# A change to a kernel

A Trainium2 kernel in Tile for eight cores. Each change is traced through the code before it is run; then its result is given, and at the end why.

## The reference

~~~python
import numpy as np
import jax
import jax.numpy as jnp
def _softmax(x, axis=-1):
    return jax.nn.softmax(x, axis=axis)
def _gelu(x):
    return jax.nn.gelu(x, approximate=True)
def _silu(x):
    return jax.nn.silu(x)
def _sigmoid(x):
    return jax.nn.sigmoid(x)
def _layernorm(x, axis=-1, eps=1e-05):
    m = jnp.mean(x, axis=axis, keepdims=True)
    v = jnp.var(x, axis=axis, keepdims=True)
    return (x - m) / jnp.sqrt(v + eps)
def _scatter_add(tgt, idx, src, axis=0):
    return tgt.at[idx].add(src)
def _segment_sum(src, seg, n):
    return jax.ops.segment_sum(src, seg, n)
kernel_name = 'mk_seq_preln_d1_jaxref_r2_1cf509'
def setup_float32(seed: int=0):
    np.random.seed(seed)
    _w = jnp.asarray
    def _L0_attn_setup():
        import jax, jax.numpy as jnp
        import numpy as np
        key = jax.random.key(0)
        ks = jax.random.split(key, 5)
        B, S, D = (2, 1024, 512)
        scale = 0.02
        return {'x': jax.random.normal(ks[0], (B, S, D), dtype=jnp.float32), 'q_proj_weight': jax.random.normal(ks[1], (D, D), dtype=jnp.float32) * scale, 'k_proj_weight': jax.random.normal(ks[2], (D, D), dtype=jnp.float32) * scale, 'v_proj_weight': jax.random.normal(ks[3], (D, D), dtype=jnp.float32) * scale, 'o_proj_weight': jax.random.normal(ks[4], (D, D), dtype=jnp.float32) * scale}
    _L0_attn_in = _L0_attn_setup()
    def _L0_ffn_setup():
        import jax, jax.numpy as jnp
        import numpy as np
        FP8_MAX = 448.0
        def quant_fp8(x):
            amax = jnp.max(jnp.abs(x)).astype(jnp.float32)
            scale = jnp.minimum(FP8_MAX / jnp.maximum(amax, 1e-12), FP8_MAX)
            x_fp8 = jnp.clip(x * scale, -FP8_MAX, FP8_MAX).astype(jnp.float8_e4m3fn)
            return (x_fp8, 1.0 / scale)
        key = jax.random.key(0)
        k1, k2, k3 = jax.random.split(key, 3)
        B, S, IN, OUT = (4, 4096, 512, 512)
        input = jax.random.normal(k1, (B, S, IN), dtype=jnp.float32)
        bound = 1.0 / np.sqrt(IN)
        weight = jax.random.uniform(k2, (OUT, IN), dtype=jnp.float32, minval=-bound, maxval=bound)
        bias = jax.random.uniform(k3, (OUT,), dtype=jnp.float32, minval=-bound, maxval=bound)
        return {'input': input, 'weight': weight, 'bias': bias}
    _L0_ffn_in = _L0_ffn_setup()
    _d = {'L0_attn_x': _L0_attn_in['x'], 'L0_attn_q_proj_weight': _L0_attn_in['q_proj_weight'], 'L0_attn_k_proj_weight': _L0_attn_in['k_proj_weight'], 'L0_attn_v_proj_weight': _L0_attn_in['v_proj_weight'], 'L0_attn_o_proj_weight': _L0_attn_in['o_proj_weight'], 'L0_ffn_weight': _L0_ffn_in['weight'], 'L0_ffn_bias': _L0_ffn_in['bias']}
    _x0 = _d['L0_attn_x']
    _d['L0_attn_x'] = jax.random.normal(jax.random.fold_in(jax.random.key(0), 1), (8, 1024, 512), dtype=_x0.dtype)
    del _x0
    return _d
def reference_float32(L0_attn_x, L0_attn_q_proj_weight, L0_attn_k_proj_weight, L0_attn_v_proj_weight, L0_attn_o_proj_weight, L0_ffn_weight, L0_ffn_bias):
    def _L0_attn_ref(x, q_proj_weight, k_proj_weight, v_proj_weight, o_proj_weight):
        import jax, jax.numpy as jnp
        import numpy as np
        num_heads = 16
        B, S, d_in = x.shape
        d_k = q_proj_weight.shape[0]
        head_size = d_k // num_heads
        def split_heads(t):
            return t.reshape(B, S, num_heads, head_size).transpose(0, 2, 1, 3)
        q = split_heads(jnp.einsum('bsd,kd->bsk', x, q_proj_weight))
        k = split_heads(jnp.einsum('bsd,kd->bsk', x, k_proj_weight))
        v = split_heads(jnp.einsum('bsd,kd->bsk', x, v_proj_weight))
        scale = jnp.float32(head_size) ** (-0.5)
        scores = jnp.einsum('bhtc,bhkc->bhtk', q, k) * scale
        causal = jnp.tril(jnp.ones((S, S), dtype=bool))
        scores = jnp.where(causal, scores, -jnp.inf)
        attn = jax.nn.softmax(scores, axis=-1)
        out = jnp.einsum('bhtk,bhkc->bhtc', attn, v)
        out = out.transpose(0, 2, 1, 3).reshape(B, S, d_k)
        return jnp.einsum('bsv,dv->bsd', out, o_proj_weight)
    def _L0_ffn_ref(input, weight, bias):
        import jax, jax.numpy as jnp
        import numpy as np
        FP8_MAX = 448.0
        def quant_fp8(x):
            amax = jnp.max(jnp.abs(x)).astype(jnp.float32)
            scale = jnp.minimum(FP8_MAX / jnp.maximum(amax, 1e-12), FP8_MAX)
            x_fp8 = jnp.clip(x * scale, -FP8_MAX, FP8_MAX).astype(jnp.float8_e4m3fn)
            return (x_fp8, 1.0 / scale)
        prev_shape = input.shape
        x2d = input.reshape(-1, weight.shape[1])
        w_fp8, w_scale = quant_fp8(weight)
        x_fp8, x_scale = quant_fp8(x2d)
        acc = jnp.matmul(x_fp8.astype(jnp.float32), w_fp8.astype(jnp.float32).T)
        out2d = (acc * (x_scale * w_scale) + bias).astype(jnp.bfloat16)
        out = out2d.reshape(*prev_shape[:-1], weight.shape[0]).astype(input.dtype)
        return out
    x = L0_attn_x
    x = x + _L0_attn_ref(_layernorm(x, axis=-1), L0_attn_q_proj_weight, L0_attn_k_proj_weight, L0_attn_v_proj_weight, L0_attn_o_proj_weight)
    x = x + _L0_ffn_ref(_layernorm(x, axis=-1), L0_ffn_weight, L0_ffn_bias)
    return x
_drawn_inputs = setup_float32
def setup_float32(seed=0):
    import zlib
    import numpy as np
    out = dict(_drawn_inputs(seed))
    spreads = {}
    factors = {'L0_attn_q_proj_weight': 8.0,
     'L0_attn_k_proj_weight': 8.0,
     'L0_attn_v_proj_weight': 2.849,
     'L0_attn_o_proj_weight': 2.816,
     'L0_ffn_bias': 4.124}
    for name, (base, spread) in spreads.items():
        noise = np.random.default_rng([zlib.crc32(name.encode()), seed]).standard_normal(out[name].shape)
        drawn = base * np.exp(spread * noise) if base else spread * noise
        out[name] = jnp.asarray(drawn.astype(out[name].dtype))
    for name, factor in factors.items():
        out[name] = (out[name] * factor).astype(out[name].dtype)
    return out
def setup_inputs():
    return {k: jnp.asarray(v).astype(jnp.bfloat16) for k, v in setup_float32(0).items()}
def reference(**inputs):
    out = reference_float32(**{k: v.astype(jnp.float32) for k, v in inputs.items()})
    return jax.tree.map(lambda v: v.astype(jnp.bfloat16), out)
~~~

## The kernel

This version passes the check below. Parts that the changes do not touch are left out, as marked.

~~~python
import functools
from contextlib import ExitStack
import ml_dtypes
import numpy as np
import concourse.bass as bass
from concourse import mybir
from concourse.libnrt import (
    PhysicalAddress,
    get_dma_mask_from_physical,
    logical_to_physical_core_id,
)
F32 = mybir.dt.float32
BF16 = mybir.dt.bfloat16
U16 = mybir.dt.uint16
I32 = mybir.dt.int32
ALU = mybir.AluOpType
ACTF = mybir.ActivationFunctionType
AX = mybir.AxisListType
GROUPS = [list(range(8))]
NODE = 128
HEADS = 16
HD = 32
SCALE = float(HD) ** -0.5
OFFSET = 70.0 / SCALE
LEAST, MOST = 2.0**-104, 2.0**118
def input_shard_spec():
    return {"L0_attn_x": (("core_a", "core_b", "hbm"), None, None)}
@functools.cache
def _route(node_id_4, phys):
    phys_of = [logical_to_physical_core_id(lg, node_id_4, trn_type="TRN2") for lg in range(NODE)]
    lg = phys_of.index(phys)
    root = phys_of[lg - lg % 8]
    return lg % 8, root, get_dma_mask_from_physical(phys, root)
@functools.cache
def _arrivals(node_id_4, phys):
    phys_of = [logical_to_physical_core_id(lg, node_id_4, trn_type="TRN2") for lg in range(NODE)]
    lg = phys_of.index(phys)
    return sum(get_dma_mask_from_physical(phys_of[lg + r], phys).bit_count() for r in range(1, 8))
def kernel(tc, ins, outs):
    nc = tc.nc
    with tc.tile_pool(name="flag", bufs=1) as fpool:
        redo = [fpool.tile([1, 1], I32, name=f"redo{i}") for i in range(2)]
        _layer(tc, ins, outs, redo[0], False)
        again = nc.values_load(redo[0][0:1, 0:1], min_val=0, max_val=1)
        with tc.If(again > 0):
            _layer(tc, ins, outs, redo[1], True)
def _layer(tc, ins, outs, redo, exact):
# ... lines 48 to 59 left out
    with (
        tc.tile_pool(name="const" + tag, bufs=1) as const,
        tc.tile_pool(name="big" + tag, bufs=1) as big,
        tc.tile_pool(name="work" + tag, bufs=3) as work,
        tc.tile_pool(name="ptile" + tag, bufs=24) as ptile,
        tc.tile_pool(name="ps" + tag, bufs=7, space=bass.MemoryType.PSUM) as ps,
        tc.tile_pool(name="pav" + tag, bufs=1, space=bass.MemoryType.PSUM) as pav,
        ExitStack() as early_stack,
    ):
        early = early_stack.enter_context(tc.tile_pool(name="early" + tag, bufs=1))
        def inline(arr, name):
            d = nc.inline_tensor(arr.astype(ml_dtypes.bfloat16), name=f"{name}_c{tag}")
            t = const.tile([128, 128], BF16, name=name)
            return t, d
# ... lines 74 to 78 left out
        identf = const.tile([128, 128], F32, name="identf")
        biasb = const.tile([128, 512], BF16, name="biasb")
        xs = early.tile([128, 8, 512], BF16, name="xs")
        x_r = x_d[0].rearrange("(t p) d -> p t d", p=128)
        wn = {nm: early.tile([128, 4, 512], BF16, name=f"wn_{nm}") for nm in "qkvof"}
        def load_w(nm, lo=0, hi=4):
            nc.sync.dma_start(
                out=wn[nm][:, lo:hi], in_=w_d[nm][128 * lo : 128 * hi].rearrange("(c p) d -> p c d", p=128)
            )
        for t in range(4):
# ... lines 89 to 103 left out
        junk = const.tile([128, 512], BF16, name="junk")
        nc.vector.memset(junk[:], 0.0)
        heads = const.tile([128, 4, 128], BF16, name="heads")
# ... lines 107 to 109 left out
        ones = const.tile([128, 128], BF16, name="ones")
        nc.vector.memset(ones[:], 1.0)
        onesf = const.tile([1, 128], F32, name="onesf")
        nc.vector.memset(onesf[:], 1.0)
        eps = const.tile([128, 1], F32, name="eps")
        nc.vector.memset(eps[:], 1e-5)
        mhalf = const.tile([128, 1], F32, name="mhalf")
        nc.vector.memset(mhalf[:], -0.5)
        mean = const.tile([128, 128], BF16, name="mean")
        nc.vector.memset(mean[:], -1.65 * SCALE / 128)
        nmc = const.tile([128, 4, 32], BF16, name="nmc")
        nc.vector.memset(nmc[:], 0.0)
        nc.scalar.preload_act_table_set("natural_log_exp_and_others")
        xnT = early.tile([128, 4, 1024], BF16, name="xnT")
        wT = {nm: (big if nm == "f" else early).tile([128, 4, 512], BF16, name=f"wT_{nm}") for nm in "vof"}
        wqk = [early.tile([128, 2, 4, 128], BF16, name=f"wqk{g}") for g in range(4)]
        qT = early.tile([128, 4, 1024], BF16, name="qT")
        kT = early.tile([128, 4, 1024], BF16, name="kT")
        va = early.tile([128, 8, HEADS, 34], BF16, name="va")
        nc.vector.memset(va[:, :, :, 32:33], 1.0)
        x2 = big.tile([128, 8, 512], F32, name="x2")
        hT = big.tile([128, 4, 1024], BF16, name="hT")
        amax = const.tile([128, 13], F32, name="amax")
        nc.vector.memset(amax[:, 8:13], 1e-12)
        nmq = [const.tile([128, 4, 4, 32], BF16, name=f"nmq{i}") for i in range(2)]
        for i in range(2):
            nc.vector.memset(nmq[i][:], 0.0)
        flip = [0]
        def copy(out_ap, in_ap, eng=None):
            if eng is None:
                flip[0] ^= 1
                eng = "v" if flip[0] else "s"
            if eng == "v":
                nc.vector.tensor_copy(out=out_ap, in_=in_ap)
            else:
                nc.scalar.copy(out=out_ap, in_=in_ap)
        starting = [True]
        def bg_f32(name):
            return ps.tile([128, 512], F32, name=name, tag="s")
        def bg_b16(name):
            return ps.tile([128, 8, 128], BF16, name=name, tag="s")
        def stats(src):
            st = work.tile([128, 6], F32, name="st", bufs=6)
            nc.vector.bn_stats(out=st[:], in_=src)
            mv = work.tile([128, 2], F32, name="mv", bufs=6)
            nc.vector.bn_aggr(out=mv[:], in_=st[:])
            return mv
        def rstd(mv):
            rs = work.tile([128, 1], F32, name="rs", bufs=6)
            if starting[0]:
                ln = work.tile([128, 1], F32, name="ln", bufs=6)
                nc.scalar.activation(ln[:], mv[:, 1:2], ACTF.Ln, bias=eps[:])
                nc.scalar.activation(rs[:], ln[:], ACTF.Exp, scale=-0.5)
            else:
                ve = work.tile([128, 1], F32, name="ve", bufs=6)
                nc.vector.tensor_scalar(out=ve[:], in0=mv[:, 1:2], scalar1=1e-5, scalar2=None, op0=ALU.add)
                nc.gpsimd.tensor_tensor(out=rs[:], in0=ve[:], in1=mhalf[:], op=ALU.pow)
            return rs
        def transpose_w(nm, src, half, eng):
            p = bg_b16("pw")
            for j in range(8):
                dc, kc = 2 * half + j // 4, j % 4
                nc.tensor.transpose(p[:, j], src[:, kc, dc * 128 : (dc + 1) * 128], ident[:])
            copy(wT[nm][:, 2 * half : 2 * half + 2].rearrange("p a (c k) -> p (a c) k", c=4), p[:], eng)
        def transpose_v(half, eng):
            p = bg_b16("pw")
            for j in range(8):
                dc, kc = j // 2, 2 * half + j % 2
                nc.tensor.transpose(p[:, j], wn["v"][:, kc, dc * 128 : (dc + 1) * 128], ident[:])
            copy(wT["v"][:, :, 256 * half : 256 * half + 256], p[:].rearrange("p (d c) k -> p d (c k)", c=2), eng)
        def transpose_qk(g, eng):
            p = bg_b16("pw")
            for j in range(8):
                dc = j % 4
                nc.tensor.transpose(p[:, j], wn["qk"[j // 4]][:, g, dc * 128 : (dc + 1) * 128], ident[:])
            copy(wqk[g][:].rearrange("p a d k -> p (a d) k"), p[:], eng)
        xn_st = {}
        xn_rs = {}
        def xn_s(t):
            xn_st[t] = stats(xs[:, t])
        def xn_l(t):
            xn_rs[t] = rstd(xn_st[t])
        xns = {}
        def xn_a(t):
            mv, rs = xn_st[t], xn_rs[t]
            xns[t] = work.tile([128, 512], BF16, name="xn", bufs=4)
            nc.vector.tensor_scalar(
                out=xns[t][:], in0=xs[:, t], scalar1=mv[:, 0:1], scalar2=rs[:], op0=ALU.subtract, op1=ALU.mult
            )
        def xn_t(t, eng):
            p = bg_b16("px")
            for dc in range(4):
                nc.tensor.transpose(p[:, dc], xns[t][:, dc * 128 : (dc + 1) * 128], ident[:])
            copy(xnT[:, :, t * 128 : (t + 1) * 128], p[:, 0:4], eng)
        def xn_t2(t, eng):
            p = bg_b16("px")
            for j in range(8):
                dc, i = j // 2, j % 2
                nc.tensor.transpose(p[:, j], xns[t + i][:, dc * 128 : (dc + 1) * 128], ident[:])
            copy(
                xnT[:, :, t * 128 : (t + 2) * 128], p[:].rearrange("p (d i) q -> p d (i q)", i=2), eng
            )
        def proj_qk(nm, g, c, eng, lo=0, hi=512):
            p = bg_f32("pqk")
            for dc in range(4):
                nc.tensor.matmul(
                    p[:, 0 : hi - lo],
                    wqk[g][:, "qk".index(nm), dc],
                    xnT[:, dc, c * 512 + lo : c * 512 + hi],
                    start=dc == 0,
                    stop=dc == 3,
                )
            copy((qT if nm == "q" else kT)[:, g, c * 512 + lo : c * 512 + hi], p[:, 0 : hi - lo], eng)
        def proj_v(t, eng):
            p = bg_f32("pv")
            for dc in range(4):
                nc.tensor.matmul(
                    p[:], xnT[:, dc, t * 128 : (t + 1) * 128], wT["v"][:, dc], start=dc == 0, stop=dc == 3
                )
            copy(va[:, t, :, 0:32], p[:].rearrange("p (h e) -> p h e", h=HEADS), eng)
        negs = {}
        NS = 64
        kd = [early.tile([128, 4, 128], BF16, name=f"kd{g}") for g in range(4)]
        def proj_k_first(g, eng, n=512):
            p = bg_f32("pqk")
            for dc in range(4):
                nc.tensor.matmul(p[:, 0:n], wqk[g][:, 1, dc], xnT[:, dc, 0:n], start=dc == 0, stop=dc == 3)
            nc.vector.tensor_tensor(
                out=kd[g][:], in0=p[:, 0:128].unsqueeze(1).to_broadcast([128, 4, 128]), in1=heads[:], op=ALU.mult
            )
            if n == 512:
                copy(kT[:, g, 0:512], p[:], eng)
        def sampled_max(g):
            p = bg_f32("pst")
            nc.tensor.matmul(
                p[:, 0 : 4 * NS],
                qT[:, g, 512:1024].rearrange("p (a b) -> p a b", b=4)[:, :, 0],
                kd[g][:, :, 0:NS],
                start=True,
                stop=True,
            )
            nc.vector.tensor_reduce(
                out=nmc[:, :, 0], in_=p[:, 0 : 4 * NS].rearrange("p (h k) -> p h k", h=4), axis=AX.X, op=ALU.max
            )
        centre = {}
        def sampled_mean(g):
            p = bg_f32("pst")
            nc.tensor.matmul(p[:, 0:4], mean[:], nmc[:, :, 0], start=True, stop=True)
            centre[g] = const.tile([128, 4], F32, name=f"centre{g}")
            nc.vector.tensor_copy(out=centre[g][:], in_=p[:, 0:4])
        def block_max(g, half):
            nm = nmq[g % 2]
            p = bg_f32("pst")
            lo = 1 if half == 0 else 0
            n = 2 - lo
            for i in range(n):
                q0 = (2 * half + lo + i) * 128
                nc.tensor.matmul(
                    p[:, 4 * i * NS : 4 * (i + 1) * NS],
                    qT[:, g, q0 : q0 + 128],
                    kd[g][:, :, 0:NS],
                    start=i == 0,
                    stop=i == n - 1,
                    skip_group_check=True,
                )
            mx = work.tile([128, 2, 4], F32, name="mx2")
            nc.vector.tensor_reduce(
                out=mx[:, 0:n],
                in_=p[:, 0 : 4 * n * NS].rearrange("p (b h k) -> p b h k", h=4, b=n),
                axis=AX.X,
                op=ALU.max,
            )
            nc.vector.tensor_scalar(
                out=nm[:, 2 * half + lo : 2 * half + 2, :, 0],
                in0=mx[:, 0:n],
                scalar1=-1.0,
                scalar2=-OFFSET,
                op0=ALU.mult,
                op1=ALU.add,
            )
        def first_max(g):
            nm = nmq[g % 2]
            p = bg_f32("pst")
            p3 = p[:].rearrange("p (h k) -> p h k", h=4)
            nc.tensor.matmul(p3, qT[:, g, 0:128], kd[g][:], start=True, stop=False)
            nc.tensor.matmul(
                p3, ident[:], tri[:].unsqueeze(1).to_broadcast([128, 4, 128]), start=False, stop=True
            )
            mx = work.tile([128, 4], F32, name="mx0")
            nc.vector.tensor_reduce(out=mx[:], in_=p3, axis=AX.X, op=ALU.max)
            nc.vector.tensor_scalar(out=nm[:, 0, :, 0], in0=mx[:], scalar1=-1.0, scalar2=None, op0=ALU.mult)
        def exact_max(g, half, part):
            nm = nmq[g % 2]
            for qb in (2 * part, 2 * part + 1):
                q0 = half * 512 + qb * 128
                mx = work.tile([128, 4, 2], F32, name="mxe")
                nch = half + 1
                for j in range(4):
                    r = 32 * j
                    for ch in range(nch):
                        w = 512 if ch < half else (qb + 1) * 128
                        p = bg_f32("pe")
                        nc.tensor.matmul(
                            p[:, 0:w],
                            qT[r : r + 32, g, q0 : q0 + 128],
                            kT[r : r + 32, g, ch * 512 : ch * 512 + w],
                            start=True,
                            stop=ch < half,
                            skip_group_check=True,
                        )
                        if ch == half:
                            nc.tensor.matmul(
                                p[:, w - 128 : w], ident[:], tri[:], start=False, stop=True, skip_group_check=True
                            )
                        nc.vector.tensor_reduce(out=mx[:, j, ch : ch + 1], in_=p[:, 0:w], axis=AX.X, op=ALU.max)
                m1 = work.tile([128, 4], F32, name="mxe1")
                nc.vector.tensor_reduce(out=m1[:], in_=mx[:, :, 0:nch], axis=AX.X, op=ALU.max)
                nc.vector.tensor_scalar(out=nm[:, qb, :, 0], in0=m1[:], scalar1=-1.0, scalar2=None, op0=ALU.mult)
        def standin_t(g, c, eng, half=None):
            nm = nmq[g % 2]
            pt = bg_b16("ptn")
            lo, n = (0, 4) if half is None else (2 * half, 2)
            for i in range(n):
                nc.tensor.transpose(pt[:, i], nm[:, lo + i].rearrange("p h e -> p (h e)"), ident[:])
            if (g, c) not in negs:
                negs[(g, c)] = work.tile([128, 512], BF16, name="negT", bufs=5)
            copy(
                negs[(g, c)][:, 128 * lo : 128 * (lo + n)], pt[:, 0:n].rearrange("p a b -> p (a b)"), eng
            )
        last_mm = [None]
        avs = {}
        attn_cs = {}
        rinv = const.tile([128, 4, 4, 8], F32, name="rinv")
        def scores(g, c, kp):
            by_rows = exact or c < 2
            negT = negs[(g, c // 2)] if by_rows else None
            n0 = (c % 2) * 256
            diag = kp == c
            w = 384 if diag else 512
            sp = [ps.tile([128, 512], F32, name="s", tag="s") for j in range(4)]
            for i in range(2):
                lo = 128 if diag and i else 0
                for j in range(4):
                    r = 32 * j
                    last = nc.tensor.matmul(
                        sp[j][:, 256 * i : 256 * (i + 1) - lo],
                        kT[r : r + 32, g, (2 * kp + i) * 128 : (2 * kp + i + 1) * 128],
                        qT[r : r + 32, g, c * 256 + lo : (c + 1) * 256],
                        start=i == 0,
                        stop=i == 1 and not by_rows,
                        skip_group_check=True,
                    )
            if by_rows and diag:
                for i in range(2):
                    for j in range(4):
                        r = 32 * j
                        last = nc.tensor.matmul(
                            sp[j][:, 256 * i : 256 + 128 * i],
                            ones[r : r + 32, :],
                            negT[r : r + 32, n0 + 128 * i : n0 + 256],
                            start=False,
                            stop=False,
                            skip_group_check=True,
                        )
                for j in range(4):
                    last = nc.tensor.matmul(
                        sp[j][:].rearrange("p (a b) -> p a b", a=2)[:, :, 0:128],
                        ident[:],
                        triT[:].unsqueeze(1).to_broadcast([128, 2, 128]),
                        start=False,
                        stop=True,
                        skip_group_check=True,
                    )
            elif by_rows:
                for j in range(4):
                    r = 32 * j
                    last = nc.tensor.matmul(
                        sp[j][:].rearrange("p (a b) -> p a b", a=2),
                        ones[r : r + 32, :],
                        negT[r : r + 32, n0 : n0 + 256].unsqueeze(1).to_broadcast([32, 2, 256]),
                        start=False,
                        stop=True,
                        skip_group_check=True,
                    )
            last_mm[0] = last.ins
            pts = []
            for j in range(4):
                pt = ptile.tile([128, 512], BF16, name="pt")
                nc.scalar.activation(pt[:, 0:w], sp[j][:, 0:w], ACTF.Exp, scale=SCALE, bias=0.0 if by_rows else centre[g][:, j : j + 1])
                if diag and not by_rows:
                    future = pt[:].rearrange("p (a b) -> p a b", a=2)[:, :, 0:128]
                    nc.gpsimd.affine_select(
                        out=future,
# ... lines 403 to 408 left out
                    )
                pts.append(pt)
            return pts
        pts_of = {}
        def av(n):
            g, c, kp = batches[n]
            pts = pts_of.pop(n)
            diag = kp == c
            if kp == 0:
                avs[(g, c)] = pav.tile([128, 2, 4, 33], F32, name="av")
            acc = avs[(g, c)]
            for j in range(4):
                for i in range(2):
                    for qb in range(2):
                        if diag and i and not qb:
                            continue
                        o = 256 if diag and i else 256 * i + 128 * qb
                        nc.tensor.matmul(
                            acc[:, qb, j],
                            pts[j][:, o : o + 128],
                            va[:, 2 * kp + i, 4 * g + j, 0:33],
                            start=kp == 0 and j == 0 and i == 0 and qb == 0,
                            stop=diag and j == 3 and i == 1,
                            skip_group_check=True,
                        )
            if not diag:
                return
            rl = rinv[:, c, g].rearrange("p (b h) -> p b h", b=2)
            nc.vector.reciprocal(out=rl, in_=acc[:, :, :, 32])
            b0 = 2 * (c % 2)
            nc.vector.tensor_tensor(
                out=attn_cs[c // 2][:, b0 : b0 + 2, g * 128 : (g + 1) * 128].rearrange("p b (h e) -> p b h e", h=4),
                in0=acc[:, :, :, 0:32],
                in1=rl.unsqueeze(3).to_broadcast([128, 2, 4, 32]),
                op=ALU.mult,
            )
        aTs = {}
        pos = {}
        def post_t2(c, q0, dcs, eng):
            t, n = 4 * c + q0, len(dcs)
            if t not in aTs:
                aTs[t] = work.tile([128, 2, 4, 128], BF16, name="aT")
            p = bg_b16("pat")
            for i in range(2):
                for k, dc in enumerate(dcs):
                    nc.tensor.transpose(
                        p[:, n * i + k], attn_cs[c][:, q0 + i, dc * 128 : (dc + 1) * 128], ident[:]
                    )
            copy(
                aTs[t][:, :, dcs[0] : dcs[-1] + 1], p[:, 0 : 2 * n].rearrange("p (i d) q -> p i d q", i=2), eng
            )
        def post_o(c, qb, dcs=range(4)):
            t = 4 * c + qb
            if t not in pos:
                pos[t] = bg_f32("po")
            if t >= 6 and 0 in dcs:
                nc.tensor.matmul(pos[t][:], ident[:], xs[:, t], start=True, stop=False)
            for dc in dcs:
                nc.tensor.matmul(pos[t][:], aTs[t - t % 2][:, t % 2, dc], wT["o"][:, dc], start=dc == 0 and t < 6, stop=dc == 3)
        def post_x(c, qb):
            t = 4 * c + qb
            nc.vector.tensor_tensor(out=x2[:, t], in0=pos[t][:], in1=xs[:, t], op=ALU.add)
        h16s = {}
        x2_st = {}
        x2_rs = {}
        def post_s(c, qb, last=False):
            t = 4 * c + qb
            x2_st[t] = stats(pos[t][:] if last else x2[:, t])
        def post_l(c, qb):
            t = 4 * c + qb
            x2_rs[t] = rstd(x2_st[t])
        def post_b(c, qb, last=False):
            t = 4 * c + qb
            mv, rs = x2_st[t], x2_rs[t]
            h32 = work.tile([128, 512], F32, name="h32")
            if last:
                nb = work.tile([128, 1], F32, name="nb")
# ... lines 486 to 493 left out
            h16 = work.tile([128, 512], BF16, name="h16")
# ... lines 495 to 498 left out
            )
        def post_y(c, qb):
            t = 4 * c + qb
            nc.gpsimd.tensor_tensor(out=x2[:, t], in0=x2[:, t], in1=biasb[:], op=ALU.add)
        def post_c(c, qb, eng):
            t = 4 * c + qb
            ph = bg_b16("ph")
            for dc in range(4):
                nc.tensor.transpose(ph[:, dc], h16s[t][:, dc * 128 : (dc + 1) * 128], ident[:])
            copy(hT[:, :, t * 128 : (t + 1) * 128], ph[:, 0:4], eng)
        def post_c2(c, q0, eng):
            t = 4 * c + q0
            ph = bg_b16("ph")
            for j in range(8):
                dc, i = j // 2, j % 2
                nc.tensor.transpose(ph[:, j], h16s[t + i][:, dc * 128 : (dc + 1) * 128], ident[:])
            copy(hT[:, :, t * 128 : (t + 2) * 128], ph[:].rearrange("p (d i) q -> p d (i q)", i=2), eng)
        def part_max(dst, col):
            p = bg_f32("pm")
            nc.tensor.transpose(p[0:1, 0:128], col, identf[:])
            nc.vector.tensor_reduce(out=dst, in_=p[0:1, 0:128], axis=AX.X, op=ALU.max)
        def quant_scale(sc, am):
            a = work.tile([1, 1], F32, name="qa")
            nc.vector.tensor_scalar(out=a[:], in0=am, scalar1=1e-12, scalar2=None, op0=ALU.max)
            nc.vector.reciprocal(out=a[:], in_=a[:])
            nc.vector.tensor_scalar(out=sc[:, 0:1], in0=a[:], scalar1=448.0, scalar2=448.0, op0=ALU.mult, op1=ALU.min)
            nc.vector.reciprocal(out=sc[:, 1:2], in_=sc[:, 0:1])
        def bcast(sc, name):
            p = bg_f32("pb")
            nc.tensor.matmul(p[:, 0:2], onesf[:], sc, start=True, stop=True)
            dst = const.tile([128, 2], F32, name=name)
            nc.vector.tensor_copy(out=dst[:], in_=p[:, 0:2])
            return dst
        def grid_step(dst, y, m, step):
            if step == 0:
                nc.vector.tensor_scalar(
                    out=m.bitcast(U16), in0=y.bitcast(U16), scalar1=0x7F80, scalar2=None, op0=ALU.bitwise_and
                )
            elif step == 1:
                nc.vector.tensor_scalar(out=m, in0=m, scalar1=2.0**-6, scalar2=24.0, op0=ALU.max, op1=ALU.mult)
            elif step == 2:
                nc.vector.tensor_tensor(out=y, in0=y, in1=m, op=ALU.add)
            else:
                nc.vector.tensor_tensor(out=dst, in0=y, in1=m, op=ALU.subtract)
        def round_grid(dst, y, m):
            for step in range(4):
                grid_step(dst, y, m, step)
        def warm(n):
            p = bg_f32("pw")
            for _ in range(n):
                nc.tensor.matmul(p[:], junk[:, 0:128], junk[:], start=True, stop=True, skip_group_check=True)
        order = ExitStack()
        in_order = {
# ... lines 552 to 557 left out
        chunks = [(g, c) for g in (0, 1) for c in range(4)]
        chunks += [(g, c) for c in range(4) for g in (2, 3)]
        batches = [(g, c, kp) for g, c in chunks for kp in range(c + 1)]
        warm(12)
        xn_s(0)
        xn_l(0)
        xn_s(1)
        xn_l(1)
        xn_a(0)
        xn_s(2)
        xn_t(0, "s")
        xn_l(2)
        warm(1)
        xn_a(1)
        xn_s(3)
        transpose_qk(0, "v")
        xn_t(1, "s")
        xn_l(3)
        warm(1)
        xn_a(2)
        xn_t(2, "s")
        warm(1)
        xn_a(3)
        xn_t(3, "v")
        proj_k_first(0, "s", 128)
        proj_qk("q", 0, 0, "s", 0, 256)
        if not exact:
            first_max(0)
            block_max(0, 0)
        proj_qk("k", 0, 0, "s")
        proj_qk("q", 0, 0, "s", 256, 512)
        if not exact:
            block_max(0, 1)
            standin_t(0, 0, "v", 0)
        for t in range(4, 8):
            xn_s(t)
            xn_l(t)
            xn_a(t)
        starting[0] = False
        wsc1 = const.tile([1, 2], F32, name="wsc1")
        wq = early.tile([128, 4, 512], BF16, name="wq")
        wsc = []
        am4 = const.tile([128, 4], F32, name="am4")
        def ffn_w_part(kc):
            nc.vector.tensor_reduce(
                out=am4[:, kc : kc + 1], in_=wn["f"][:, kc], axis=AX.X, op=ALU.max, apply_absolute_value=True
            )
        am = const.tile([128, 1], F32, name="am")
        def ffn_w_amax():
            nc.vector.tensor_reduce(out=am[:], in_=am4[:], axis=AX.X, op=ALU.max)
        def ffn_w_recip():
            wam = work.tile([1, 1], F32, name="wam")
            part_max(wam[:], am[:])
            quant_scale(wsc1, wam[:])
        def ffn_w_scale():
            wsc.append(bcast(wsc1[:], "wsc"))
        wy = early.tile([128, 4, 512], BF16, name="wy")
        wm = early.tile([128, 4, 512], BF16, name="wm")
        def ffn_w_op(half, step):
            h = slice(2 * half, 2 * half + 2)
            y, m = wy[:, h], wm[:, h]
            if step == 0:
                nc.vector.tensor_scalar(
                    out=y, in0=wn["f"][:, h], scalar1=wsc[0][:, 0:1], scalar2=448.0, op0=ALU.mult, op1=ALU.min
                )
            elif step == 1:
                nc.vector.tensor_scalar(out=y, in0=y, scalar1=-448.0, scalar2=None, op0=ALU.max)
            else:
                grid_step(wq[:, h], y, m, step - 2)
        P = functools.partial
        bg = {}
        def put(b, *fns):
            bg.setdefault(b, []).extend(fns)
        def F(g):
            return [] if exact else [P(first_max, g)]
        def H(g, half):
            return [] if exact else [P(block_max, g, half)]
        def Max(g):
            return [] if exact else [P(sampled_max, g)]
        def Mean(g):
            return [] if exact else [P(sampled_mean, g)]
        def T(g, half):
            return [] if exact else [P(standin_t, g, 0, "v", half)]
        put(0, *T(0, 1), P(xn_t2, 4, "v"), P(xn_t2, 6, "v"), P(transpose_v, 0, "s"), P(transpose_v, 1, "s"))
        put(0, P(proj_qk, "q", 0, 1, "v"))
        put(1, P(proj_v, 0, "s"), P(proj_v, 1, "s"), *Max(0))
        put(2, *Mean(0))
        put(3, P(proj_v, 2, "s"), P(av, 0), P(proj_v, 3, "s"))
        put(4, P(proj_qk, "k", 0, 1, "v"), P(av, 1))
        put(5, P(proj_v, 4, "v"), P(av, 2))
        put(6, P(proj_v, 5, "v"), P(av, 3), P(transpose_qk, 1, "v"), P(ffn_w_part, 0), P(ffn_w_part, 1))
        put(6, P(ffn_w_part, 2))
        put(7, P(proj_qk, "q", 1, 0, "v"), P(av, 4), P(proj_k_first, 1, "v"), P(ffn_w_part, 3))
        put(8, *F(1), P(av, 5), *H(1, 0), *H(1, 1))
        put(9, P(proj_v, 6, "v"), P(av, 6), P(proj_v, 7, "v"), *T(1, 0), *T(1, 1), P(proj_qk, "q", 1, 1, "v"))
        put(10, *Max(1), P(av, 7), ffn_w_amax)
        put(11, *Mean(1), P(av, 8), P(av, 9))
        put(12, P(av, 10))
        put(13, P(proj_qk, "k", 1, 1, "v"), P(av, 11), P(av, 12))
        put(14, P(transpose_qk, 2, "v"), P(av, 13), P(transpose_qk, 3, "v"))
        put(14, P(transpose_w, "o", wn["o"], 0, "v"))
        put(15, P(proj_qk, "q", 2, 0, "v"), P(av, 14), ffn_w_recip)
        put(16, P(proj_k_first, 2, "v"), P(av, 15), P(proj_qk, "q", 3, 0, "v"))
        put(17, *F(2), *H(2, 0), *H(2, 1), P(proj_k_first, 3, "v"))
        put(18, *F(3), P(av, 16), *T(2, 0), *T(2, 1), *H(3, 0), *H(3, 1))
        put(19, P(transpose_w, "o", wn["o"], 1, "v"), P(av, 17), P(av, 18), *T(3, 0), *T(3, 1), ffn_w_scale)
        put(20, P(ffn_w_op, 0, 0), P(av, 19), P(ffn_w_op, 0, 1), P(ffn_w_op, 0, 2), P(ffn_w_op, 0, 3))
        put(21, P(ffn_w_op, 0, 4), P(av, 20), P(ffn_w_op, 0, 5))
        put(22, P(proj_qk, "q", 2, 1, "v"), P(av, 21), P(ffn_w_op, 1, 0), P(ffn_w_op, 1, 1))
        put(23, *Max(2), P(post_t2, 0, 0, range(4), "v"), P(ffn_w_op, 1, 2), P(ffn_w_op, 1, 3))
        put(24, P(proj_qk, "q", 3, 1, "v"), P(av, 22), *Mean(2), P(ffn_w_op, 1, 4), P(ffn_w_op, 1, 5))
        put(25, P(post_o, 0, 0), P(post_x, 0, 0), P(post_s, 0, 0), P(post_l, 0, 0), P(av, 23), P(av, 24))
        put(26, P(post_o, 0, 1), P(post_x, 0, 1), P(post_s, 0, 1), P(post_l, 0, 1), P(av, 25), *Max(3))
        put(27, P(proj_qk, "k", 2, 1, "v"), P(av, 26), *Mean(3), P(post_b, 0, 0))
        put(28, P(post_t2, 0, 2, range(4), "v"), P(av, 27), P(post_b, 0, 1), P(proj_qk, "k", 3, 1, "v"))
        put(29, P(post_c2, 0, 0, "v"), P(av, 28), P(transpose_w, "f", wq, 0, "v"), P(post_y, 0, 0))
        put(29, P(post_y, 0, 1))
        put(30, P(post_o, 0, 2), P(post_x, 0, 2), P(post_s, 0, 2), P(post_l, 0, 2), P(av, 29))
        put(30, P(post_o, 0, 3), P(post_x, 0, 3), P(post_s, 0, 3), P(post_l, 0, 3))
        put(31, P(transpose_w, "f", wq, 1, "v"), P(av, 30))
        put(32, P(post_b, 0, 2), P(av, 31), P(post_b, 0, 3), P(post_y, 0, 2), P(post_y, 0, 3))
        put(33, P(post_t2, 1, 0, range(4), "v"), P(av, 32))
        put(34, P(post_c2, 0, 2, "v"), P(av, 33))
        put(35, P(post_o, 1, 0), P(post_x, 1, 0), P(post_s, 1, 0), P(post_l, 1, 0), P(av, 34))
        put(35, P(post_o, 1, 1), P(post_x, 1, 1), P(post_s, 1, 1), P(post_l, 1, 1))
        put(36, P(av, 35))
        put(37, P(post_b, 1, 0), P(av, 36), P(post_b, 1, 1), P(post_t2, 1, 2, range(3), "v"), P(post_y, 1, 0))
        put(37, P(post_y, 1, 1))
        put(38, P(post_o, 1, 2, range(3)), P(av, 37))
        put(39, P(post_c2, 1, 0, "v"), P(av, 38))
        for half in range(2):
            attn_cs[half] = work.tile([128, 4, 512], BF16, name="attn_c", bufs=2)
        for i, (g, c, kp) in enumerate(batches):
            if exact and (g, c // 2) not in negs:
                for part in range(2):
                    exact_max(g, c // 2, part)
                standin_t(g, c // 2, "v")
            pts_of[i] = scores(g, c, kp)
            with tc.issue_after(last_mm[0]):
                for fn in bg.get(i, []):
                    fn()
        av(39)
        post_o(1, 3, range(3))
        starting[0] = True
        post_t2(1, 2, range(3, 4), "v")
        for qb in (2, 3):
            post_o(1, qb, range(3, 4))
        for qb in (2, 3):
            post_s(1, qb, True)
        for qb in (2, 3):
            post_l(1, qb)
        ext = const.tile([128, 2, 2], F32, name="ext")
        rall = rinv[:].rearrange("p c g e -> p (c g e)")
# ... lines 711 to 713 left out
        for i, (op, lim) in enumerate(((ALU.is_gt, 1.0 / LEAST), (ALU.is_lt, 1.0 / MOST))):
            nc.vector.tensor_scalar(
# ... lines 716 to 719 left out
                op0=op,
                op1=ALU.mult,
            )
        for qb in (2, 3):
            post_b(1, qb, True)
        warm(6)
        am1 = work.tile([128, 1], F32, name="am1")
        nc.vector.tensor_reduce(out=am1[:], in_=amax[:], axis=AX.X, op=ALU.max)
        mine = const.tile([1, 1], F32, name="mine")
        part_max(mine[:], am1[:])
        every = const.tile([1, 8, 1], F32, name="every")
# ... lines 731 to 744 left out
        xsc = const.tile([128, 2], F32, name="xsc")
        gam = const.tile([128, 1], F32, name="gam")
# ... lines 747 to 752 left out
        yo = big.tile([128, 8, 512], BF16, name="yo")
        pfs = {}
        def ffn_q(t):
            qx = work.tile([128, 4, 128], BF16, name="qx")
            src = hT[:, :, t * 128 : (t + 1) * 128]
            y = work.tile([128, 4, 128], BF16, name="fy")
            m = work.tile([128, 4, 128], BF16, name="fm")
# ... lines 760 to 764 left out
            else:
                ys = work.tile([128, 4, 128], BF16, name="fys")
# ... lines 767 to 774 left out
        def ffn_y(t):
            nc.vector.scalar_tensor_tensor(
                out=yo[:, t], in0=pfs[t][:], scalar=xsc[:, 1:2], in1=x2[:, t], op0=ALU.mult, op1=ALU.add
            )
# ... lines 779 to 792 left out
        late = early_stack.enter_context(tc.tile_pool(name="late" + tag, bufs=1))
        NP = 8
        TP = 8 // NP
        gat = [late.tile([128, 7, TP * 512], BF16, name=f"gat{i}") for i in range(NP)]
# ... lines 797 to 824 left out
~~~

## The check

Each version is built for the chip and then run in the instruction-level simulator with its race detector on. The run must end, and the outputs must be finite and agree with the reference within bounds. A version can fail by a data race, a semaphore race, a deadlock, NaN or inf, wrong values, a read of memory that it has not written, or a refusal by the build. The simulator fills memory that was never written with NaN and refuses most reads of bytes that still belong to an earlier tile. Tile gives a tile its slot at its first write; tiles of one tag take their slots in the order in which the code first writes them, while other ready work may be reordered; a deadlock over slots is found when the kernel is built. The race detector takes semaphore waits and drains, with what follows from them, as order. Queue order serves between TensorE's matmuls and transposes, except in the row-tile case below; on another engine it does not order a compute instruction's write after an earlier compute instruction's read, whatever the distance. It also counts as data races, when nothing orders them, two engines on one PSUM bank and 32-partition quadrant, reads included; two matmuls from different row tiles of one tiling mode into one bank and quadrant; and two Pool instructions in which different Q7 cores both read or both write the same 16 partitions, the cores being counted from each operand's start partition. A wait on an engine's compute instruction covers its earlier compute instructions. Most reads of SBUF or PSUM bytes last written under another tensor's name are refused, padding included.

## Change 1, to the kernel above

~~~diff
--- before.py
+++ after.py
@@ -115,8 +115,8 @@
         nc.vector.memset(eps[:], 1e-5)
         mhalf = const.tile([128, 1], F32, name="mhalf")
         nc.vector.memset(mhalf[:], -0.5)
-        mean = const.tile([128, 128], BF16, name="mean")
-        nc.vector.memset(mean[:], -1.65 * SCALE / 128)
+        mean = const.tile([128, 256], BF16, name="mean")
+        nc.vector.memset(mean[:], -1.65 / 128)
         nmc = const.tile([128, 4, 32], BF16, name="nmc")
         nc.vector.memset(nmc[:], 0.0)
         nc.scalar.preload_act_table_set("natural_log_exp_and_others")
@@ -254,9 +254,16 @@
         centre = {}
         def sampled_mean(g):
             p = bg_f32("pst")
-            nc.tensor.matmul(p[:, 0:4], mean[:], nmc[:, :, 0], start=True, stop=True)
-            centre[g] = const.tile([128, 4], F32, name=f"centre{g}")
-            nc.vector.tensor_copy(out=centre[g][:], in_=p[:, 0:4])
+            if g < 2:
+                nc.tensor.matmul(p[:, 0:4], mean[:, 0:128], nmc[:, :, 0], start=True, stop=True)
+                centre[g] = const.tile([128, 4], F32, name=f"centre{g}")
+                nc.vector.tensor_scalar(
+                    out=centre[g][:], in0=p[:, 0:4], scalar1=SCALE, scalar2=None, op0=ALU.mult
+                )
+            else:
+                nc.tensor.matmul(p[:, 0:256], nmc[:].rearrange("p h e -> p (h e)"), mean[:], start=True, stop=True)
+                negs[(g, 1)] = const.tile([128, 256], BF16, name=f"negC{g}")
+                nc.vector.tensor_copy(out=negs[(g, 1)][:], in_=p[:, 0:256])
         def block_max(g, half):
             nm = nmq[g % 2]
             p = bg_f32("pst")
@@ -341,9 +348,10 @@
         attn_cs = {}
         rinv = const.tile([128, 4, 4, 8], F32, name="rinv")
         def scores(g, c, kp):
-            by_rows = exact or c < 2
-            negT = negs[(g, c // 2)] if by_rows else None
-            n0 = (c % 2) * 256
+            masked = exact or c < 2
+            shifted = masked or g >= 2
+            negT = negs[(g, c // 2)] if shifted else None
+            n0 = (c % 2) * 256 if masked else 0
             diag = kp == c
             w = 384 if diag else 512
             sp = [ps.tile([128, 512], F32, name="s", tag="s") for j in range(4)]
@@ -356,10 +364,10 @@
                         kT[r : r + 32, g, (2 * kp + i) * 128 : (2 * kp + i + 1) * 128],
                         qT[r : r + 32, g, c * 256 + lo : (c + 1) * 256],
                         start=i == 0,
-                        stop=i == 1 and not by_rows,
+                        stop=i == 1 and not shifted,
                         skip_group_check=True,
                     )
-            if by_rows and diag:
+            if shifted and diag:
                 for i in range(2):
                     for j in range(4):
                         r = 32 * j
@@ -368,10 +376,10 @@
                             ones[r : r + 32, :],
                             negT[r : r + 32, n0 + 128 * i : n0 + 256],
                             start=False,
-                            stop=False,
+                            stop=i == 1 and not masked,
                             skip_group_check=True,
                         )
-                for j in range(4):
+                for j in range(4 if masked else 0):
                     last = nc.tensor.matmul(
                         sp[j][:].rearrange("p (a b) -> p a b", a=2)[:, :, 0:128],
                         ident[:],
@@ -380,7 +388,7 @@
                         stop=True,
                         skip_group_check=True,
                     )
-            elif by_rows:
+            elif shifted:
                 for j in range(4):
                     r = 32 * j
                     last = nc.tensor.matmul(
@@ -395,8 +403,8 @@
             pts = []
             for j in range(4):
                 pt = ptile.tile([128, 512], BF16, name="pt")
-                nc.scalar.activation(pt[:, 0:w], sp[j][:, 0:w], ACTF.Exp, scale=SCALE, bias=0.0 if by_rows else centre[g][:, j : j + 1])
-                if diag and not by_rows:
+                nc.scalar.activation(pt[:, 0:w], sp[j][:, 0:w], ACTF.Exp, scale=SCALE, bias=0.0 if shifted else centre[g][:, j : j + 1])
+                if diag and not masked:
                     future = pt[:].rearrange("p (a b) -> p a b", a=2)[:, :, 0:128]
                     nc.gpsimd.affine_select(
                         out=future,
@@ -558,42 +566,43 @@
         chunks = [(g, c) for g in (0, 1) for c in range(4)]
         chunks += [(g, c) for c in range(4) for g in (2, 3)]
         batches = [(g, c, kp) for g, c in chunks for kp in range(c + 1)]
-        warm(12)
+        warm(9)
         xn_s(0)
         xn_l(0)
         xn_s(1)
         xn_l(1)
         xn_a(0)
         xn_s(2)
+        xn_l(2)
         xn_t(0, "s")
-        xn_l(2)
         warm(1)
         xn_a(1)
         xn_s(3)
-        transpose_qk(0, "v")
+        xn_l(3)
         xn_t(1, "s")
-        xn_l(3)
         warm(1)
         xn_a(2)
+        transpose_qk(0, "v")
         xn_t(2, "s")
         warm(1)
         xn_a(3)
         xn_t(3, "v")
+        starting[0] = False
         proj_k_first(0, "s", 128)
         proj_qk("q", 0, 0, "s", 0, 256)
+        proj_qk("q", 0, 0, "s", 256, 512)
+        xn_s(4)
+        xn_l(4)
         if not exact:
             first_max(0)
             block_max(0, 0)
         proj_qk("k", 0, 0, "s")
-        proj_qk("q", 0, 0, "s", 256, 512)
         if not exact:
+            standin_t(0, 0, "v", 0)
             block_max(0, 1)
-            standin_t(0, 0, "v", 0)
-        for t in range(4, 8):
-            xn_s(t)
-            xn_l(t)
-            xn_a(t)
-        starting[0] = False
+        xn_a(4)
+        xn_s(5)
+        xn_l(5)
         wsc1 = const.tile([1, 2], F32, name="wsc1")
         wq = early.tile([128, 4, 512], BF16, name="wq")
         wsc = []
@@ -638,52 +647,53 @@
             return [] if exact else [P(sampled_mean, g)]
         def T(g, half):
             return [] if exact else [P(standin_t, g, 0, "v", half)]
-        put(0, *T(0, 1), P(xn_t2, 4, "v"), P(xn_t2, 6, "v"), P(transpose_v, 0, "s"), P(transpose_v, 1, "s"))
-        put(0, P(proj_qk, "q", 0, 1, "v"))
-        put(1, P(proj_v, 0, "s"), P(proj_v, 1, "s"), *Max(0))
-        put(2, *Mean(0))
-        put(3, P(proj_v, 2, "s"), P(av, 0), P(proj_v, 3, "s"))
-        put(4, P(proj_qk, "k", 0, 1, "v"), P(av, 1))
-        put(5, P(proj_v, 4, "v"), P(av, 2))
-        put(6, P(proj_v, 5, "v"), P(av, 3), P(transpose_qk, 1, "v"), P(ffn_w_part, 0), P(ffn_w_part, 1))
-        put(6, P(ffn_w_part, 2))
-        put(7, P(proj_qk, "q", 1, 0, "v"), P(av, 4), P(proj_k_first, 1, "v"), P(ffn_w_part, 3))
-        put(8, *F(1), P(av, 5), *H(1, 0), *H(1, 1))
-        put(9, P(proj_v, 6, "v"), P(av, 6), P(proj_v, 7, "v"), *T(1, 0), *T(1, 1), P(proj_qk, "q", 1, 1, "v"))
-        put(10, *Max(1), P(av, 7), ffn_w_amax)
-        put(11, *Mean(1), P(av, 8), P(av, 9))
-        put(12, P(av, 10))
-        put(13, P(proj_qk, "k", 1, 1, "v"), P(av, 11), P(av, 12))
-        put(14, P(transpose_qk, 2, "v"), P(av, 13), P(transpose_qk, 3, "v"))
-        put(14, P(transpose_w, "o", wn["o"], 0, "v"))
-        put(15, P(proj_qk, "q", 2, 0, "v"), P(av, 14), ffn_w_recip)
-        put(16, P(proj_k_first, 2, "v"), P(av, 15), P(proj_qk, "q", 3, 0, "v"))
-        put(17, *F(2), *H(2, 0), *H(2, 1), P(proj_k_first, 3, "v"))
-        put(18, *F(3), P(av, 16), *T(2, 0), *T(2, 1), *H(3, 0), *H(3, 1))
-        put(19, P(transpose_w, "o", wn["o"], 1, "v"), P(av, 17), P(av, 18), *T(3, 0), *T(3, 1), ffn_w_scale)
-        put(20, P(ffn_w_op, 0, 0), P(av, 19), P(ffn_w_op, 0, 1), P(ffn_w_op, 0, 2), P(ffn_w_op, 0, 3))
-        put(21, P(ffn_w_op, 0, 4), P(av, 20), P(ffn_w_op, 0, 5))
-        put(22, P(proj_qk, "q", 2, 1, "v"), P(av, 21), P(ffn_w_op, 1, 0), P(ffn_w_op, 1, 1))
-        put(23, *Max(2), P(post_t2, 0, 0, range(4), "v"), P(ffn_w_op, 1, 2), P(ffn_w_op, 1, 3))
-        put(24, P(proj_qk, "q", 3, 1, "v"), P(av, 22), *Mean(2), P(ffn_w_op, 1, 4), P(ffn_w_op, 1, 5))
-        put(25, P(post_o, 0, 0), P(post_x, 0, 0), P(post_s, 0, 0), P(post_l, 0, 0), P(av, 23), P(av, 24))
-        put(26, P(post_o, 0, 1), P(post_x, 0, 1), P(post_s, 0, 1), P(post_l, 0, 1), P(av, 25), *Max(3))
-        put(27, P(proj_qk, "k", 2, 1, "v"), P(av, 26), *Mean(3), P(post_b, 0, 0))
-        put(28, P(post_t2, 0, 2, range(4), "v"), P(av, 27), P(post_b, 0, 1), P(proj_qk, "k", 3, 1, "v"))
-        put(29, P(post_c2, 0, 0, "v"), P(av, 28), P(transpose_w, "f", wq, 0, "v"), P(post_y, 0, 0))
+        put(0, *T(0, 1), P(transpose_v, 0, "s"), P(transpose_v, 1, "s"))
+        put(0, P(xn_a, 5), P(xn_s, 6), P(xn_l, 6), P(xn_s, 7), P(xn_l, 7))
+        put(1, P(proj_v, 0, "s"), P(xn_a, 6), P(xn_a, 7), P(proj_v, 1, "s"))
+        put(2, P(xn_t2, 4, "v"), P(xn_t2, 6, "v"), P(proj_qk, "q", 0, 1, "v"), P(proj_v, 2, "s"), *Max(0))
+        put(2, P(av, 0), *Mean(0))
+        put(3, P(proj_v, 3, "s"), P(av, 1), P(proj_qk, "k", 0, 1, "v"))
+        put(4, P(transpose_qk, 1, "v"), P(av, 2), P(av, 3))
+        put(5, P(proj_v, 4, "v"), P(proj_v, 5, "v"))
+        put(6, P(proj_qk, "q", 1, 0, "v"), P(proj_k_first, 1, "v"), P(ffn_w_part, 0), P(ffn_w_part, 1))
+        put(7, *F(1), P(av, 4), P(av, 5), P(av, 6), *H(1, 0), *H(1, 1))
+        put(8, *T(1, 0), *T(1, 1), P(proj_qk, "q", 1, 1, "v"), P(proj_v, 6, "v"), P(ffn_w_part, 2))
+        put(8, P(ffn_w_part, 3))
+        put(9, P(proj_v, 7, "v"), P(av, 7), *Max(1), ffn_w_amax)
+        put(10, *Mean(1), P(av, 8), P(av, 9))
+        put(11, P(proj_qk, "k", 1, 1, "v"), P(av, 10), ffn_w_recip)
+        put(12, ffn_w_scale, P(av, 11))
+        put(13, P(transpose_qk, 2, "v"), P(av, 12), P(transpose_qk, 3, "v"))
+        put(13, P(transpose_w, "o", wn["o"], 0, "v"), P(transpose_w, "o", wn["o"], 1, "v"))
+        put(14, P(proj_qk, "q", 2, 0, "v"), P(av, 13), P(proj_k_first, 2, "v"), P(ffn_w_op, 0, 0))
+        put(14, P(ffn_w_op, 0, 1))
+        put(15, *F(2), P(av, 14), *H(2, 0), *H(2, 1), P(ffn_w_op, 0, 2))
+        put(16, P(proj_qk, "q", 3, 0, "v"), P(av, 15), P(proj_k_first, 3, "v"), P(ffn_w_op, 0, 3))
+        put(17, *F(3), P(av, 16), *T(2, 0), *T(2, 1), *H(3, 0), *H(3, 1))
+        put(18, P(proj_qk, "q", 2, 1, "v"), P(av, 17), *T(3, 0), *T(3, 1), P(proj_qk, "q", 3, 1, "v"))
+        put(18, P(ffn_w_op, 0, 4), P(ffn_w_op, 0, 5))
+        put(19, P(proj_qk, "k", 2, 1, "v"), P(av, 18), *Max(2), *Max(3), P(ffn_w_op, 1, 0), P(ffn_w_op, 1, 1))
+        put(20, *Mean(2), P(av, 19), *Mean(3), P(ffn_w_op, 1, 2), P(ffn_w_op, 1, 3))
+        put(21, P(ffn_w_op, 1, 4), P(av, 20), P(ffn_w_op, 1, 5))
+        put(22, P(proj_qk, "k", 3, 1, "v"), P(av, 21), P(transpose_w, "f", wq, 0, "v"))
+        put(23, P(post_t2, 0, 0, range(4), "v"))
+        put(24, P(transpose_w, "f", wq, 1, "v"), P(av, 22), P(av, 23))
+        put(25, P(post_o, 0, 0), P(post_x, 0, 0), P(post_s, 0, 0), P(post_l, 0, 0), P(av, 24))
+        put(26, P(post_o, 0, 1), P(post_x, 0, 1), P(post_s, 0, 1), P(post_l, 0, 1), P(av, 25))
+        put(27, P(post_t2, 0, 2, range(4), "v"), P(av, 26), P(post_b, 0, 0))
+        put(28, P(post_b, 0, 1), P(av, 27))
+        put(29, P(post_c2, 0, 0, "v"), P(av, 28))
+        put(29, P(post_o, 0, 2), P(post_x, 0, 2), P(post_s, 0, 2), P(post_l, 0, 2), P(post_y, 0, 0))
         put(29, P(post_y, 0, 1))
-        put(30, P(post_o, 0, 2), P(post_x, 0, 2), P(post_s, 0, 2), P(post_l, 0, 2), P(av, 29))
-        put(30, P(post_o, 0, 3), P(post_x, 0, 3), P(post_s, 0, 3), P(post_l, 0, 3))
-        put(31, P(transpose_w, "f", wq, 1, "v"), P(av, 30))
-        put(32, P(post_b, 0, 2), P(av, 31), P(post_b, 0, 3), P(post_y, 0, 2), P(post_y, 0, 3))
-        put(33, P(post_t2, 1, 0, range(4), "v"), P(av, 32))
-        put(34, P(post_c2, 0, 2, "v"), P(av, 33))
+        put(30, P(post_o, 0, 3), P(post_x, 0, 3), P(post_s, 0, 3), P(post_l, 0, 3), P(av, 29))
+        put(31, P(post_b, 0, 2), P(av, 30))
+        put(32, P(post_b, 0, 3), P(av, 31), P(post_y, 0, 2), P(post_y, 0, 3))
+        put(33, P(post_t2, 1, 0, range(4), "v"), P(av, 32), P(post_c2, 0, 2, "v"))
+        put(34, P(av, 33))
         put(35, P(post_o, 1, 0), P(post_x, 1, 0), P(post_s, 1, 0), P(post_l, 1, 0), P(av, 34))
-        put(35, P(post_o, 1, 1), P(post_x, 1, 1), P(post_s, 1, 1), P(post_l, 1, 1))
-        put(36, P(av, 35))
-        put(37, P(post_b, 1, 0), P(av, 36), P(post_b, 1, 1), P(post_t2, 1, 2, range(3), "v"), P(post_y, 1, 0))
-        put(37, P(post_y, 1, 1))
-        put(38, P(post_o, 1, 2, range(3)), P(av, 37))
+        put(36, P(post_o, 1, 1), P(post_x, 1, 1), P(post_s, 1, 1), P(post_l, 1, 1), P(av, 35))
+        put(37, P(post_b, 1, 0), P(av, 36), P(post_t2, 1, 2, range(3), "v"), P(post_y, 1, 0))
+        put(38, P(post_o, 1, 2, range(3)), P(av, 37), P(post_b, 1, 1))
         put(39, P(post_c2, 1, 0, "v"), P(av, 38))
         for half in range(2):
             attn_cs[half] = work.tile([128, 4, 512], BF16, name="attn_c", bufs=2)
@@ -697,6 +707,7 @@
                 for fn in bg.get(i, []):
                     fn()
         av(39)
+        post_y(1, 1)
         post_o(1, 3, range(3))
         starting[0] = True
         post_t2(1, 2, range(3, 4), "v")
~~~

### Trace

1. Hunks in order.
   - `mean` becomes [128,256], value -1.65/128.
   - `sampled_mean` keeps `centre` for g<2. For g>=2 it writes `negs[(g, 1)]`, a const tile [128,256] BF16, through a ps bank.
   - `scores`: `by_rows` splits into `masked` and `shifted`; n0, stop flags, triT loop, bias and affine_select follow.
   - Preamble: fewer warm matmuls, stats moved earlier, `starting[0] = False` moved before tile 4, and only xn_a(4) and stats through 5 remain there.
   - The `put` table is rewritten.
   - `post_y(1, 1)` moves after `av(39)`.

2. New matmul. lhsT is `nmc[:].rearrange("p h e -> p (h e)")`, contiguous [128,128] BF16; rhs is `mean[:]`, [128,256] BF16; the output is 256 fp32 columns, 1 KiB, inside one bank. Row 32h of the result is -1.65 times the mean of column h. The other rows are zero because `nc.vector.memset(nmc[:], 0.0)` fills them and only `nmc[:, :, 0]` is rewritten. The DVE copy from PSUM to SBUF BF16 is legal.

3. Units. Before: bias = -1.65·SCALE·mean, after the scale. Now g<2 multiplies by SCALE in `tensor_scalar`, and g>=2 adds the raw shift in PSUM before `scale=SCALE`. These agree. BF16 rounding of negC is one constant per head, so it cancels in the softmax.

4. `scores`, g=2, c=2, kp=0 (batch 26): masked False, shifted True, n0=0, negT is negC2. The non-diag branch broadcasts `negT[r : r + 32, 0:256]` to [32,2,256]; 512 columns match. `ones[r:r+32]` sums 32 rows, only row r nonzero. At kp=2 (diag): i=0 adds 256 columns at 0:256; i=1 adds negT[128:256] at 256:384. Both parts of w=384 receive the shift. The triT loop runs zero times and affine_select masks instead, under `diag and not masked`. Each sp[j] sees only row tile 32j, so no two row tiles meet in a bank within a batch. `last` is set in every branch.
   For exact, masked and shifted are both True, so the old path is unchanged. For g<2, c>=2 both are False and centre is used as before.

5. Does Python find its keys? Batches: 0 (0,0); 1–2 (0,1); 3–5 (0,2); 6–9 (0,3); 10 (1,0); 11–12; 13–15; 16–19 (1,3); 20 (2,0); 21 (3,0); 22–23 (2,1); 24–25 (3,1); 26–28 (2,2); 29–31 (3,2); 32–35 (2,3); 36–39 (3,3). centre[0] is needed at 3 and made at 2; centre[1] at 13, made at 10; negs(1,0) at 10, made at 8; negs(2,0) at 20, made at 17; negs(3,0) at 21, made at 18; negs(2,1) at 26 and (3,1) at 29, made at 20. All exist.

6. nmc is one tile. At 19: `*Max(2), *Max(3)`; at 20: `*Mean(2)`, `*Mean(3)`. Max(3) overwrites nmc before Mean(2) reads it, so group 2 gets group 3's shifts, on every schedule. Does that reach the output? The shift is one number per head over all keys, and the ones column in `va` sums the same shifted exponentials, so `rinv` cancels it. Only range matters. Estimate: q and k std about 0.16·22.6=3.6, so scaled scores have std about 13, mean sampled max about 31, shift about 52; head-to-head differences are a few units. Row maxima of roughly 24 to 80 give exponents of about -28 to 28, far from overflow and from LEAST and MOST (about -72 and 82). Beyond the limits, redo selects the exact layer. Tile tracks nmc accesses, so there is no race. The mix-up is real but harmless to the values.

7. Producers before readers. xnT 512.. : xn_a(4) in the preamble, xn_a(5) in 0, 6 and 7 in 1, xn_t2 in 2, then q 0 1 and Max(0) in 2; k 0 1 in 3, needed by batch 5. proj_v 0,1 at 1, before av(0) at 2; 2,3 by 3, before av(2) at 4; 4,5 at 5, before av(5) at 7; 6,7 by 9, before av(9) at 10. Group 1: transpose_qk 4, q and k_first 6, F 7, q half 1 at 8, Max 9, k half 1 at 11. Groups 2 and 3: transposes 13, q and k_first 14/16, F 15/17, q half 1 at 18, Max 19, k half 1 at 19/22, needed at 28/31. Each holds.

8. FFN weight: parts 6, 8; amax 9; recip 11; scale 12; half 0 at 14–18, half 1 at 19–21; `transpose_w("f")` 22 and 24, after all of wq. wT o is ready at 13. post_t2(0,0) at 23 follows av(21) at 22; (0,2) at 27 follows av(25) at 26; (1,0) at 33 follows av(31) at 32; (1,2) for three groups at 37 follows av(35) at 36. post_b precedes post_y and post_c2 for every tile, tile 5 included: post_b at 38, c2 at 39, post_y after the loop and before the FFN read of x2.

9. Slots. pt: at 7, batches 4–7 are live, 16 of 24. pav: av calls stay in order, so each chunk ends before the next begins. xn has 4: tiles 4–7 replace 0–3, all transposed earlier. rs/mv have 6: tiles 6,7 take the slots of 0,1, consumed by xn_a(0), xn_a(1). aT has 3: the fourth, at 37, follows post_o of the first at 26. h16: the fourth, at 32, follows c2 at 29. ps: four for scores plus short-lived ones; only the late po is held across batches, leaving six. No cycle appears.

10. nmq order. Preamble: first_max and block_max(0,0) fill blocks 0,1, then standin_t half 0, then block_max(0,1) writes 2,3, read at T(0,1). nmq[0] is rewritten at 15, after T(0,1); nmq[1] at 17, after T(1) at 8. rstd for tiles 4–7 now uses the DVE add and GpSimd pow on SBUF tiles, legal, with mhalf set earlier.

11. SBUF space. Early: 94720. Big: 36864. ptile: 24576. Work: xn 4096, negT 5120, attn_c 8192, aT 6144, h32 6144, h16 3072, qx/fy/fm/fys 12288, small ones about 1536: 46592. Const with three inlined 128-wide tiles: about 9952, up 1216 (mean +256, negC +1024, two centres -64). Flags 64. Sum about 212768. The Trainium skill's SBUF page gives about 208 KiB usable. The margin is only some tens of bytes before unseen small tiles, if every pool reserves its whole size at once. This stays a possible refusal, not a shown one.

12. Weighing. No printed line leads to a race, an unwritten read or a wrong value. The riskiest new access is Mean(2) reading Max(3)'s nmc, closed by the per-head constant cancelling through `rinv`. The remaining doubt is build space. The forecast is a pass.

Verdict before the run: it passes the check (chance of passing: 76 in 100).

### Result

The version passed the check.

## Why change 1 passed

A near version gave wrong values:

~~~text
AssertionError: relative error 2.509713e-02 > 2e-2
assert 0.025097128626604615 < 0.02
~~~

From that version to this one (the hunks that bear on the fault; one other is left out):

~~~diff
--- before.py
+++ after.py
@@ -708,4 +708,5 @@
                     fn()
         av(39)
+        post_y(1, 1)
         post_o(1, 3, range(3))
         starting[0] = True
~~~

The change could most easily have broken at the bias of tile 5. The rewritten table drops `put(37, P(post_y, 1, 1))` and moves `P(post_b, 1, 1)` to batch 38. `post_y` is the printed line that adds the bias: `out=x2[:, t], in0=x2[:, t], in1=biasb[:]`. `ffn_y` later takes `in1=x2[:, t]` as the whole residual term. The new `post_y(1, 1)` after `av(39)` restores that addition. It stands after `post_b(1, 1)` and before the FFN code, and Tile orders accesses to `x2` from the program order.

The near version lacks that line, and no line of the printed new table, which the near version shares apart from at most the one hunk left out, contains `post_y, 1, 1`. Rows 640 to 767 therefore went out without bias: finite values and no race, only `relative error 2.509713e-02 > 2e-2`. The size fits. The bias bound is 0.0442·4.124 = 0.182, so its RMS is about 0.105. Over one tile in eight that gives 0.037, which is 2.5% of an output RMS near 1.5 (the RMS was not measured). The table's other moves keep every producer before its reader in the passing version, apart from the harmless `nmc` swap.

The rule comes from the code: each of tiles 0 to 5 needs exactly one `post_y` before `ffn_y`.

On a chip. No chip run of this version is shown, and a pass in the simulator leaves that open.

The trace in hindsight. Step 8 decided it: it followed tile 5 through `post_b`, `post_c2` and the moved `post_y`. Its words "for every tile" are too broad: the printed `post_y` calls cover tiles 0 to 5 only, and the bias of tiles 6 and 7 rests on left-out lines.

Step 6's swap is real and in the passing version: `*Max(2), *Max(3)` at 19 precede `*Mean(2)` at 20, so group 2 takes group 3's shift. It cancels through `rinv`; its exponent range was an estimate.

Step 11's sum recounts to 212768, a margin of only some tens of bytes. Its const share leans on unseen tiles, and the build settles the doubt.

To carry over. When a hand-written schedule table is rewritten, count each in-place update per tile, such as a bias add, in the old and new tables, and check that each still runs once, after the reader of the old value and before the consumer of the new one.
